# A change to a kernel

A Trainium2 kernel in raw Bass. Each change is traced through the code before it is run; then its result is given, and at the end why.

## The inputs

From the reference program:

~~~python
kernel_name = 'mk_flamingo_gated_d4_seqx_r4_3864b2'
~~~

The reference program's inputs, by name, type and shape:

~~~text
x: float32 [8, 256, 512]
ctx_2048: float32 [8, 256, 512]
g_xattn: float32 [4]
g_ffn: float32 [4]
L0_xattn_w: float32 [512]
L0_xattn_u: float32 [512]
L0_ffn_w_gate_up: float32 [2816, 512]
L0_ffn_w_down: float32 [512, 1408]
L0_ffn_norm_weight: float32 [512]
L1_xattn_Wq: float32 [512, 512]
L1_xattn_Wg: float32 [512, 512]
L1_xattn_bg: float32 [512]
L1_xattn_Wkv: float32 [1024, 512]
L1_xattn_Wo: float32 [512, 512]
L1_ffn_ln_gamma: float32 [512]
L1_ffn_ln_beta: float32 [512]
L1_ffn_spline_bases: float32 [64, 8, 16]
L1_ffn_spline_slopes: float32 [64, 8, 16]
L1_ffn_output_scale: float32 [64]
L2_xattn_time_decay: float32 [512]
L2_xattn_time_first: float32 [512]
L2_ffn_router_w: float32 [8, 512]
L2_ffn_down_w: float32 [8, 16, 512]
L2_ffn_up_w: float32 [8, 512, 16]
L3_xattn_decay: float32 []
L3_xattn_W_in: float32 [512, 512]
L3_xattn_b_in: float32 [512]
L3_xattn_W_out: float32 [512, 512]
L3_xattn_b_out: float32 [512]
L3_xattn_gamma: float32 [512]
L3_xattn_beta: float32 [512]
L3_ffn_Wq: float32 [512, 512]
L3_ffn_keys: float32 [4, 128, 2, 64]
L3_ffn_e_down: float32 [4096, 512]
L3_ffn_e_up: float32 [4096, 512]
~~~

## The kernel

This version passes the check below. Parts that the changes do not touch are left out, as marked.

~~~python
from contextlib import ExitStack
import concourse.bass as bass
from concourse import mybir
ALU = mybir.AluOpType
ACT = mybir.ActivationFunctionType
F32 = mybir.dt.float32
BF16 = mybir.dt.bfloat16
U32 = mybir.dt.uint32
AX = mybir.AxisListType
P = 128
B, T, D = 8, 256, 512
N = B * T
NT = N // P
DC = D // P
TB = T // P
# ... lines 16 to 19 left out
def here(i, h):
    return 2 * i + h + 3
def before(i, h):
    return 2 * i + h + 1
def both(i):
    return 2 * i + 4
class Phase:
# ... lines 27 to 29 left out
    def sb(self, name, shape, dt=F32):
        return self.ctx.enter_context(self.nc.sbuf_tensor(f"{self.name}_{name}", shape, dt))
    def ps(self, name, shape, dt=F32):
        return self.ctx.enter_context(self.nc.psum_tensor(f"{self.name}_{name}", shape, dt))
    def sem(self, name):
        s = self.ctx.enter_context(self.nc.semaphore(f"{self.name}_{name}"))
        self.sems.append(s)
        return s
    def pair_sem(self, name):
        s = self.sem(name)
        self.pairs.append(s)
        return s
# ... lines 42 to 52 left out
def row_stats(dve, stats, m, var, w1, w2, step, at):
    dve.tensor_tensor(w1, stats[:, :, 1], stats[:, :, 4], ALU.add).then_inc(step, 1)
    dve.tensor_tensor(w2, stats[:, :, 1], stats[:, :, 4], ALU.subtract).then_inc(step, 1)
# ... lines 56 to 62 left out
def rsqrt(dve, act_ask, act_said, asked, out, a, root, w, step, at):
    dve.wait_ge(step, at)
    dve.sem_inc(act_ask, 1)
    dve.wait_ge(act_said, asked)
    dve.reciprocal(out, root).then_inc(step, 1)
# ... lines 68 to 76 left out
def setup_phase(nc, R, A):
    ph = Phase(nc, "setup")
    g = ph.sb("g", [P, 8])
    x_in, g_in = [ph.sem(f"x_in{k}") for k in range(4)], ph.sem("g_in")
    zeroed, made, gated, stated = ph.sem("zeroed"), ph.sem("made"), ph.sem("gated"), ph.sem("stated")
    X, ident, identb, ones, tg, stats = R["X"], R["ident"], R["identb"], R["ones"], R["tg"], R["stats"]
    block = ph.start()
    QT = NT // 4
    @block.sync
    def _(sp):
        for k in range(4):
            sp.dma_start(X[:, k * QT:(k + 1) * QT, :],
                         A["x"].rearrange("(t p) c -> p t c", p=P)[:, k * QT:(k + 1) * QT, :]).then_inc(x_in[k], 16)
        sp.dma_start(g[:, 0:4], A["g_xattn"].partition_broadcast(P)).then_inc(g_in, 16)
        sp.dma_start(g[:, 4:8], A["g_ffn"].partition_broadcast(P)).then_inc(g_in, 16)
    @block.gpsimd
    def _(pool):
        pool.memset(ident[:, :], 0.0).then_inc(zeroed, 1)
        pool.memset(ones[:, :], 1.0).then_inc(made, 1)
        pool.memset(R["magic"][:, 0:1], MAGIC)
        pool.memset(R["magic"][:, 1:2], -MAGIC)
        pool.wait_ge(zeroed, 1)
        pool.affine_select(out=ident[:, :], in_=ident[:, :], compare_op=ALU.not_equal, fill=1.0, base=0,
                           pattern=[[-1, P]], channel_multiplier=1).then_inc(made, 1)
    @block.scalar
    def _(act):
        act.wait_ge(g_in, 32)
        act.activation(tg[:, :], g[:, :], ACT.Tanh).then_inc(gated, 1)
    @block.vector
    def _(dve):
        dve.wait_ge(made, 2)
        dve.tensor_copy(identb[:, :], ident[:, :]).then_inc(stated, 1)
        for k in range(4):
            dve.wait_ge(x_in[k], 16)
# ... lines 111 to 131 stand in the diff
    xn_ready, xn_used, k_ready = ph.pair_sem("xn_ready"), ph.pair_sem("xn_used"), ph.pair_sem("k_ready")
    o_ready, da_ready, de_ready, dg_ready, gc_ready = (ph.pair_sem(n) for n in ("o_ready", "da", "de", "dg", "gc"))
    a_ready, e_ready, g_ready, ev_ready = (ph.pair_sem(n) for n in ("a_ready", "e_ready", "g_ready", "ev_ready"))
# ... lines 135 to 141 stand in the diff
                     allow_slow_non_contiguous=True).then_inc(wu_in, 16)
# ... lines 143 to 184 stand in the diff
                    last = act.activation(a[h][:, c, :], a[h][:, c, :], ACT.Exp, bias=w[:, c:c + 1])
                last.then_inc(a_ready, 1)
                act.wait_ge(de_ready, here(i, h))
# ... lines 188 to 218 stand in the diff
        dve.wait_ge(step, n)
        dve.tensor_scalar(var[:, :], var[:, :], LN_EPS, None, ALU.add).then_inc(step, 1)
        n = rsqrt(dve, asked, rooted, 1, rstd[:, :], var[:, :], root[:, :], w1[:, :], step, n + 1)
        for h in range(2):
            dve.memset(o[h][:, :, 0:1], NEG).then_inc(step, 1)
            dve.memset(p[h][:, :, 0:1], 0.0).then_inc(step, 1)
            dve.memset(q[h][:, :, 0:1], 0.0).then_inc(step, 1)
        dve.wait_ge(wu_in, 32)
        if negate_exp:
            dve.wait_ge(w_ready, 1)
# ... lines 229 to 245 stand in the diff
                last.then_inc(o_ready, 1)
            for h in range(2):
                dve.wait_ge(o_ready, here(i, h))
                dve.tensor_tensor(a[h][:, :, :], o[h][:, :, 0:T], o[h][:, :, 1:T + 1], ALU.subtract).then_inc(da_ready, 1)
                dve.tensor_tensor(e[h][:, :, :], kT[h][:, :, :], o[h][:, :, 1:T + 1], ALU.subtract).then_inc(de_ready, 1)
            for h in range(2):
                dve.wait_ge(dg_ready, here(i, h))
# ... lines 253 to 290 stand in the diff
                dve.wait_ge(x_ready, here(i, h))
                for j in range(TB):
# ... lines 293 to 298 stand in the diff
    F = A["L0_ffn_w_downT"].shape[0]
    FC = F // P
    wgu, wd = ph.sb("wgu", [P, DC, 2 * F]), ph.sb("wd", [P, FC, D])
    junk = ph.sb("junk", [P, 2 * F], BF16)
    sums, tot, scale = ph.sb("sums", [P, DC + 1]), ph.sb("tot", [P, 2]), ph.sb("scale", [P, 2])
    s_ps = ph.ps("s_ps", [P, DC + 1])
    wgu_in, wd_in = [ph.sem(f"wgu_in{c}") for c in range(DC)], ph.sem("wd_in")
    summed, d_summed, added, step = ph.sem("summed"), ph.sem("d_summed"), ph.sem("added"), ph.sem("step")
    scaled, clipped, done = ph.sem("scaled"), ph.sem("clipped"), ph.sem("done")
    block = ph.start()
    parts = [(wgu[:, c, :], wgu_q[:, c, :], 0) for c in range(DC)] + [(wd[:, :, :], wd_q[:, :, :], 1)]
    @block.sync
    def _(sp):
        for c in range(DC):
            sp.dma_start(wgu[:, c, :], A["L0_ffn_w_gate_upT"][c * P:(c + 1) * P, :]).then_inc(wgu_in[c], 16)
        sp.dma_start(wd[:, :, :], A["L0_ffn_w_downT"].rearrange("(f p) n -> p f n", p=P)).then_inc(wd_in, 16)
    @block.tensor
    def _(pe):
        pe.wait_ge(summed, DC)
        pe.wait_ge(d_summed, 1)
        pe.matmul(s_ps[:, :], lhsT=R["ones"][:, :], rhs=sums[:, :], start=True, stop=True).then_inc(added, 1)
    @block.scalar
    def _(act):
        for c in range(DC):
            act.wait_ge(wgu_in[c], 16)
            if c:
                act.wait_ge(summed, c)
            act.activation(junk[:, :], wgu[:, c, :], ACT.Abs, accum_out=sums[:, c:c + 1]).then_inc(summed, 1)
        act.wait_ge(step, 5)
        for w, _, k in parts:
            act.activation(w, w, ACT.Identity, scale=scale[:, k:k + 1], bias=R["magic"][:, 0:1]).then_inc(scaled, 1)
        for n, (w, q, _) in enumerate(parts):
            act.wait_ge(clipped, n + 1)
# ... lines 332 to 338 left out
    def _(dve):
        dve.wait_ge(wd_in, 16)
        dve.tensor_reduce(sums[:, DC:DC + 1], wd[:, :, :].rearrange("p f n -> p (f n)"), AX.X, ALU.add,
                          apply_absolute_value=True).then_inc(d_summed, 1)
        dve.wait_ge(added, 1)
        dve.tensor_reduce(tot[:, 0:1], s_ps[:, 0:DC], AX.X, ALU.add).then_inc(step, 1)
        dve.tensor_copy(tot[:, 1:2], s_ps[:, DC:DC + 1]).then_inc(step, 1)
# ... lines 346 to 349 left out
        dve.reciprocal(scale[:, :], unit[:, 0:2]).then_inc(step, 1)
    ph.end()
def bitnet_phase(nc, R, A, wgu_q, wd_q, unit, gate):
    ph = Phase(nc, "L0f")
    X, identb, tg, stats, magic = R["X"], R["identb"], R["tg"], R["stats"], R["magic"]
    F = wd_q.shape[1] * P
    FC = F // P
    NP = NT // 2
    CH = [(j, min(512, F - j)) for j in range(0, F, 512)]
    NCH = len(CH)
    m, var, r1, r2, root, w1, w2 = (ph.sb(n, [P, NT]) for n in ("m", "var", "r1", "r2", "root", "w1", "w2"))
    nw = ph.sb("nw", [P, D])
    def two(n, shape, dt=F32):
        return [ph.sb(f"{n}{h}", shape, dt) for h in range(2)]
    xn, xq, xqT = two("xn", [P, D]), two("xq", [P, D], BF16), two("xqT", [P, DC, P], BF16)
    s = two("s", [P, 8])
    rl, hid = two("rl", [P, 512]), two("hid", [P, F])
    hq, hqT = two("hq", [P, F], BF16), two("hqT", [P, FC, P], BF16)
    x_ps = ph.ps("x_ps", [P, DC, P], BF16)
    g_ps, u_ps = [ph.ps(f"g_ps{k}", [P, 512]) for k in range(2)], [ph.ps(f"u_ps{k}", [P, 512]) for k in range(2)]
    h_ps = [ph.ps(f"h_ps{k}", [P, 8, P], BF16) for k in range(2)]
    o_ps = ph.ps("o_ps", [P, D])
    nw_in, step, asked, rooted = ph.sem("nw_in"), ph.sem("step"), ph.sem("asked"), ph.sem("rooted")
    xn_ready, xw_ready, am_ready, ac_ready, ar_ready, as_ready = (ph.pair_sem(n) for n in ("xn", "xw", "am", "ac", "ar", "as"))
    xm_ready, xq_ready, x_turned, xqT_ready = (ph.pair_sem(n) for n in ("xm", "xq", "x_turned", "xqT"))
    gu_ready, rl_ready, sq_ready, hid_ready = (ph.pair_sem(n) for n in ("gu", "rl", "sq", "hid"))
    hm_ready, c3_ready, hc_ready, hr_ready, hs_ready, hk_ready, hq_ready = (ph.pair_sem(n) for n in ("hm", "c3", "hc", "hr", "hs", "hk", "hq"))
    h_turned, hqT_ready, o_ready, x_ready, st_ready = (ph.pair_sem(n) for n in ("h_turned", "hqT", "o", "x", "st"))
# ... lines 378 to 382 left out
    def _(pe):
        def front(i):
            for h in range(2):
                pe.wait_ge(xq_ready, here(i, h))
                pe.wait_ge(xqT_ready, here(i, h) - 1)
                for c in range(DC):
                    last = pe.transpose(x_ps[:, c, :], xq[h][:, c * P:(c + 1) * P], identb[:, :])
                last.then_inc(x_turned, 1)
# ... lines 391 to 402 left out
        def down(i, h):
# ... lines 404 to 409 left out
            pe.wait_ge(x_ready, here(i, h) - 1)
# ... lines 411 to 413 left out
        front(0)
        up(0, 0)
        up(0, 1)
        front(1)
        with pe.Fori(0, NP - 2) as i:
# ... lines 419 to 421 left out
            front(i + 2)
# ... lines 423 to 430 left out
    def _(act):
        for n in range(2):
            act.wait_ge(asked, n + 1)
            act.activation(root[:, :], var[:, :], ACT.Sqrt).then_inc(rooted, 1)
        def used(i, h):
            return 1 if isinstance(i, int) and i == 0 else 2 * NCH * i - NCH * (1 - h) + 2
        def front(i):
            for h in range(2):
                act.wait_ge(x_turned, here(i, h))
                act.wait_ge(gu_ready, used(i, h))
                act.activation(xqT[h][:, :, :], x_ps[:, :, :], ACT.Copy).then_inc(xqT_ready, 1)
        def up(i, h):
            for j, (f0, fn) in enumerate(CH):
                k = NCH * h + j
                act.wait_ge(gu_ready, 2 * NCH * i + k + 3)
                act.activation(rl[k % 2][:, 0:fn], g_ps[k % 2][:, 0:fn], ACT.Relu).then_inc(rl_ready, 1)
                act.wait_ge(rl_ready, 2 * NCH * i + k + 3)
                act.activation(rl[k % 2][:, 0:fn], rl[k % 2][:, 0:fn], ACT.Square).then_inc(sq_ready, 1)
        def down(i, h):
            act.wait_ge(h_turned, here(i, h))
            act.wait_ge(o_ready, before(i, h))
            act.activation(hqT[h][:, 0:8, :], h_ps[0][:, :, :], ACT.Copy)
            act.activation(hqT[h][:, 8:FC, :], h_ps[1][:, 0:FC - 8, :], ACT.Copy).then_inc(hqT_ready, 1)
        front(0)
        up(0, 0)
        up(0, 1)
        front(1)
        with act.Fori(0, NP - 2) as i:
# ... lines 459 to 461 left out
            front(i + 2)
# ... lines 463 to 470 left out
    def _(pool):
        def round_hidden(i, h):
            pool.wait_ge(hk_ready, here(i, h))
            pool.wait_ge(h_turned, before(i, h))
            pool.tensor_tensor(hq[h][:, :], hid[h][:, :], magic[:, 1:2].to_broadcast([P, F]), ALU.add).then_inc(hq_ready, 1)
# ... lines 476 to 479 left out
    def _(dve):
# ... lines 481 to 485 left out
        n = rsqrt(dve, asked, rooted, 1, r1[:, :], var[:, :], root[:, :], w1[:, :], step, n + 2)
# ... lines 487 to 492 left out
        n = rsqrt(dve, asked, rooted, 2, r2[:, :], var[:, :], root[:, :], w1[:, :], step, n + 3)
        dve.wait_ge(step, n)
        dve.wait_ge(nw_in, 16)
        def front(i):
            for h in range(2):
                t = 2 * i + h
                dve.wait_ge(xm_ready, before(i, h))
                dve.tensor_scalar(xn[h][:, :], X[:, t, :], m[:, bass.ds(t, 1)], r1[:, bass.ds(t, 1)],
                                  ALU.subtract, ALU.mult).then_inc(xn_ready, 1)
            for h in range(2):
                dve.wait_ge(xn_ready, here(i, h))
                dve.tensor_tensor(xn[h][:, :], xn[h][:, :], nw[:, :], ALU.mult).then_inc(xw_ready, 1)
            for h in range(2):
                dve.wait_ge(xw_ready, here(i, h))
                dve.wait_ge(as_ready, before(i, h))
                dve.tensor_reduce(s[h][:, 0:1], xn[h][:, :], AX.X, ALU.max, apply_absolute_value=True).then_inc(am_ready, 1)
            for h in range(2):
                t = 2 * i + h
                dve.wait_ge(am_ready, here(i, h))
                dve.tensor_scalar(s[h][:, 0:1], s[h][:, 0:1], r2[:, bass.ds(t, 1)], 1e-5, ALU.mult, ALU.max).then_inc(ac_ready, 1)
            for h in range(2):
                dve.wait_ge(ac_ready, here(i, h))
                dve.reciprocal(s[h][:, 1:2], s[h][:, 0:1]).then_inc(ar_ready, 1)
            for h in range(2):
                t = 2 * i + h
                dve.wait_ge(ar_ready, here(i, h))
                dve.tensor_scalar(s[h][:, 1:2], s[h][:, 1:2], 127.0, r2[:, bass.ds(t, 1)], ALU.mult, ALU.mult).then_inc(as_ready, 1)
            for h in range(2):
                dve.wait_ge(as_ready, here(i, h))
                dve.tensor_scalar(xn[h][:, :], xn[h][:, :], s[h][:, 1:2], MAGIC, ALU.mult, ALU.add).then_inc(xm_ready, 1)
            for h in range(2):
                dve.wait_ge(xm_ready, here(i, h))
                dve.wait_ge(x_turned, before(i, h))
                dve.tensor_scalar(xq[h][:, :], xn[h][:, :], MAGIC, None, ALU.subtract).then_inc(xq_ready, 1)
# ... lines 527 to 550 left out
        def out(i, h):
            t = 2 * i + h
            dve.wait_ge(o_ready, here(i, h))
            dve.scalar_tensor_tensor(X[:, bass.ds(t, 1), :], o_ps[:, :].unsqueeze(1), s[h][:, 7:8], X[:, bass.ds(t, 1), :],
                                     ALU.mult, ALU.add).then_inc(x_ready, 1)
            dve.wait_ge(x_ready, here(i, h))
            dve.bn_stats(stats[:, t, :], X[:, t, :]).then_inc(st_ready, 1)
        dve.tensor_scalar(unit[:, 2:3], unit[:, 1:2], tg[:, gate:gate + 1], None, ALU.mult).then_inc(step, 1)
        dve.wait_ge(step, n + 1)
        front(0)
# ... lines 561 to 565 left out
        front(1)
        with dve.Fori(0, NP - 2) as i:
# ... lines 568 to 572 left out
            front(i + 2)
# ... lines 574 to 585 left out
def summary_phase(nc, R, A, KV):
    ph = Phase(nc, "L1s")
    W = ph.sb("W", [P, DC, 2 * D])
    HD = 32
    mask = ph.sb("mask", [P, P // HD, HD])
    def two(n, shape, dt=F32):
        return [ph.sb(f"{n}{h}", shape, dt) for h in range(2)]
    ct, e, k, v = two("ct", [P, DC, P]), two("e", [P, D]), two("k", [P, D]), two("v", [P, DC, 2, P])
    k_ps, v_ps = [ph.ps(f"k_ps{h}", [P, D]) for h in range(2)], [ph.ps(f"v_ps{h}", [P, D]) for h in range(2)]
    s_ps = [ph.ps(f"s_ps{g}", [P, 2, 2, P]) for g in range(2)]
    w_in, c_in = ph.sem("w_in"), [ph.sem(f"c_in{h}") for h in range(2)]
    masked, filled = ph.sem("masked"), ph.sem("filled")
    kv_ready, r_ready, e_ready, k_ready, v_ready, s_ready = (ph.pair_sem(n) for n in ("kv", "r", "e", "k", "v", "s"))
    KV_ready = ph.pair_sem("KV")
    block = ph.start()
    @block.sync
    def _(sp):
        sp.dma_start(W[:, :, :], A["L1_xattn_WkvT"].rearrange("(c p) n -> p c n", p=P)).then_inc(w_in, 16)
        ctxT = A["ctxT"].rearrange("(c p) n -> p c n", p=P)
        with sp.Fori(0, B) as i:
            for h in range(2):
                sp.wait_ge(kv_ready, before(i, h))
                sp.dma_start(ct[h][:, :, :], ctxT[:, :, bass.ds((TB * i + h) * P, P)]).then_inc(c_in[h], 16)
    @block.gpsimd
    def _(pool):
        pool.memset(mask[:, :, :], 1.0).then_inc(masked, 1)
        pool.wait_ge(masked, 1)
        pool.affine_select(out=mask[:, :, :], in_=mask[:, :, :], compare_op=ALU.is_ge, fill=0.0, base=0,
                           pattern=[[-HD, P // HD], [0, HD]], channel_multiplier=1).then_inc(masked, 1)
        pool.wait_ge(masked, 2)
        pool.affine_select(out=mask[:, :, :], in_=mask[:, :, :], compare_op=ALU.is_ge, fill=0.0, base=HD - 1,
                           pattern=[[HD, P // HD], [0, HD]], channel_multiplier=-1).then_inc(masked, 1)
        for h in range(2):
            pool.memset(v[h][:, :, 1, :], 1.0).then_inc(filled, 1)
    @block.tensor
    def _(pe):
        pe.wait_ge(w_in, 16)
        pe.wait_ge(filled, 2)
        with pe.Fori(0, B) as i:
            for h in range(2):
                pe.wait_ge(c_in[h], 16 * i + 16)
                pe.wait_ge(k_ready, before(i, h))
                pe.wait_ge(v_ready, before(i, h))
                for c in range(DC):
                    pe.matmul(k_ps[h][:, :], lhsT=ct[h][:, c, :], rhs=W[:, c, 0:D], start=(c == 0), stop=(c == DC - 1))
                for c in range(DC):
                    last = pe.matmul(v_ps[h][:, :], lhsT=ct[h][:, c, :], rhs=W[:, c, D:2 * D], start=(c == 0), stop=(c == DC - 1))
                last.then_inc(kv_ready, 1)
            for h in range(2):
                pe.wait_ge(k_ready, here(i, h))
                pe.wait_ge(v_ready, here(i, h))
            pe.wait_ge(KV_ready, before(i, 1))
            for g in range(DC):
                for h in range(2):
                    last = pe.matmul(s_ps[g // 2][:, g % 2, :, :], lhsT=k[h][:, g * P:(g + 1) * P], rhs=v[h][:, g, :, :],
                                     start=(h == 0), stop=(h == 1))
                if g % 2:
                    last.then_inc(s_ready, 1)
    @block.scalar
    def _(act):
        with act.Fori(0, B) as i:
            for h in range(2):
                act.wait_ge(kv_ready, here(i, h))
                act.wait_ge(k_ready, before(i, h))
                act.activation(e[h][:, :], k_ps[h][:, :], ACT.Relu, scale=-1.0).then_inc(r_ready, 1)
                act.wait_ge(s_ready, before(i, 1))
                act.activation(v[h][:, :, 0, :], v_ps[h][:, :].rearrange("p (g e) -> p g e", g=DC), ACT.Copy).then_inc(v_ready, 1)
                act.wait_ge(r_ready, here(i, h))
                act.activation(e[h][:, :], e[h][:, :], ACT.Exp, scale=-1.0).then_inc(e_ready, 1)
    @block.vector
    def _(dve):
        dve.wait_ge(masked, 3)
        with dve.Fori(0, B) as i:
            for h in range(2):
                dve.wait_ge(e_ready, here(i, h))
                dve.wait_ge(s_ready, before(i, 1))
                dve.scalar_tensor_tensor(k[h][:, :], k_ps[h][:, :], 0.0, e[h][:, :], ALU.max, ALU.add).then_inc(k_ready, 1)
            for g in range(2):
                dve.wait_ge(s_ready, here(i, g))
                dve.tensor_tensor(KV[:, bass.ds(4 * i + 2 * g, 2), :].rearrange("p a (b n) -> p (a b) n", b=2),
                                  s_ps[g][:, :, :, :].rearrange("p a b n -> p (a b) n"),
                                  mask[:, :, :].rearrange("p a b -> p (a b)").unsqueeze(1).to_broadcast([P, 4, P]),
                                  ALU.mult).then_inc(KV_ready, 1)
    ph.end()
def linear_attention_phase(nc, R, A, KV, gate):
    ph = Phase(nc, "L1x")
    X, ident, tg, stats = R["X"], R["ident"], R["tg"], R["stats"]
    NP = B // 2
# ... lines 674 to 676 left out
    m, var, rstd, root, w1, w2 = (ph.sb(n, [P, NT]) for n in ("m", "var", "rstd", "root", "w1", "w2"))
    def two(n, shape, dt=F32):
        return [ph.sb(f"{n}{h}", shape, dt) for h in range(2)]
    xn, xT, kv = two("xn", [P, TB, D]), two("xT", [P, DC, T]), two("kv", [P, DC, 2, P])
    e, q, sg, dn, ag = two("e", [P, DC, T]), two("q", [P, DC, T]), two("sg", [P, DC, T]), two("dn", [P, DC, T]), two("ag", [P, DC, T])
    t_ps = [ph.ps(f"t_ps{j}", [P, DC, P]) for j in range(TB)]
    q_ps, g_ps, n_ps = (ph.ps(n, [P, DC, T]) for n in ("q_ps", "g_ps", "n_ps"))
    w_in, step, asked, rooted = ph.sem("w_in"), ph.sem("step"), ph.sem("asked"), ph.sem("rooted")
    xn_ready, x_turned, xT_ready, kv_ready = (ph.pair_sem(n) for n in ("xn", "x_turned", "xT", "kv"))
    qp_ready, gp_ready, r_ready, e_ready, q_ready, sg_ready = (ph.pair_sem(n) for n in ("qp", "gp", "r", "e", "q", "sg"))
    nd_ready, dn_ready, ng_ready, rd_ready, ag_ready = (ph.pair_sem(n) for n in ("nd", "dn", "ng", "rd", "ag"))
    o_ready, x_ready, st_ready = (ph.pair_sem(n) for n in ("o", "x", "st"))
# ... lines 689 to 702 left out
    def _(pe):
        def turn(i, h):
            pe.wait_ge(xn_ready, here(i, h))
            for j in range(TB):
                for c in range(DC):
                    last = pe.transpose(t_ps[j][:, c, :], xn[h][:, j, c * P:(c + 1) * P], ident[:, :])
            last.then_inc(x_turned, 1)
        def project(i, h):
            pe.wait_ge(xT_ready, here(i, h))
            pe.wait_ge(dn_ready, here(i, h) - 1)
            for o in range(DC):
                for c in range(DC):
                    last = pe.matmul(q_ps[:, o, :], lhsT=Wq[:, c, o * P:(o + 1) * P], rhs=xT[h][:, c, :],
                                     start=(c == 0), stop=(c == DC - 1))
            last.then_inc(qp_ready, 1)
            pe.wait_ge(sg_ready, here(i, h) - 1)
            for o in range(DC):
                for c in range(DC):
                    last = pe.matmul(g_ps[:, o, :], lhsT=Wg[:, c, o * P:(o + 1) * P], rhs=xT[h][:, c, :],
                                     start=(c == 0), stop=(c == DC - 1))
            last.then_inc(gp_ready, 1)
# ... lines 724 to 793 left out
    def _(dve):
# ... lines 795 to 800 left out
        def normalise(i, h):
            dve.wait_ge(x_turned, before(i, h))
            for j in range(TB):
                t = (2 * i + h) * TB + j
                last = dve.tensor_scalar(xn[h][:, j, :], X[:, t, :], m[:, bass.ds(t, 1)], rstd[:, bass.ds(t, 1)],
                                         ALU.subtract, ALU.mult)
            last.then_inc(xn_ready, 1)
# ... lines 808 to 844 left out
def linker(eng, sem, at=0):
# ... lines 846 to 852 left out
def spline_phase(nc, R, A, gate):
    ph = Phase(nc, "L1f")
    X, ident, ones, tg, stats = R["X"], R["ident"], R["ones"], R["tg"], R["stats"]
    NTL, NCL, SL, GR = 64, 8, 8, 16
    NP = NT // 2
    BIG = 1e30
    TW = 2 * SL * GR + 3
    m, var, v0, r1, r2, root, w1, w2 = (ph.sb(n, [P, NT]) for n in ("m", "var", "v0", "r1", "r2", "root", "w1", "w2"))
    keep, shift = ph.sb("keep", [P, NT]), ph.sb("shift", [P, NT])
# ... lines 862 to 873 left out
    s_ps, mm_ps = ph.ps("s_ps", [P, D]), ph.ps("mm_ps", [NTL, 2, P])
# ... lines 875 to 877 left out
    step, chain, asked, rooted = ph.sem("step"), ph.sem("chain"), ph.sem("asked"), ph.sem("rooted")
# ... lines 879 to 884 left out
    put_ready, x_ready, st_ready = ph.pair_sem("put"), ph.pair_sem("x"), ph.pair_sem("st")
# ... lines 886 to 1064 left out
def experts_phase(nc, R, A, gate):
    ph = Phase(nc, "L2f")
    X, ident, tg, stats = R["X"], R["ident"], R["tg"], R["stats"]
    E, I = 8, 16
    EI = E * I
    NP = NT // 2
    m, var, rstd, root, w1, w2 = (ph.sb(n, [P, NT]) for n in ("m", "var", "rstd", "root", "w1", "w2"))
    W, up = ph.sb("W", [P, DC, EI + E]), ph.sb("up", [P, D])
    H, LG = ph.sb("H", [P, NT, EI]), ph.sb("LG", [P, NT, E])
    MX, WT, FI, K1, MK, RM = ph.sb("MX", [P, NT]), ph.sb("WT", [P, NT, E]), ph.sb("FI", [P, E]), ph.sb("K1", [P, NT, E]), ph.sb("MK", [P, NT, E]), ph.sb("RM", [P, NT, E])
    def two(n, shape):
        return [ph.sb(f"{n}{h}", shape) for h in range(2)]
    xn, xT, a, aT = two("xn", [P, D]), two("xT", [P, DC, P]), two("a", [P, EI]), two("aT", [P, P])
    t_ps = [ph.ps(f"t_ps{h}", [P, DC, P]) for h in range(2)]
# ... lines 1079 to 1081 left out
    w_in, step, chain, asked, rooted, iota_made = (ph.sem(n) for n in ("w_in", "step", "chain", "asked", "rooted", "iota"))
    xn_ready, turned, xT_ready, h_ready, H_ready, LG_ready = (ph.pair_sem(n) for n in ("xn", "turned", "xT", "h", "H", "LG"))
    ex_asked, ex_ready = ph.sem("ex_asked"), ph.sem("ex")
    a_ready, a_turned, aT_ready, o_ready, x_ready, st_ready = (ph.pair_sem(n) for n in ("a", "a_turned", "aT", "o", "x", "st"))
# ... lines 1086 to 1193 left out
def decay_phase(nc, R, A, gate, x_dram):
    ph = Phase(nc, "L3x")
    X, ident, ones, tg, stats = R["X"], R["ident"], R["ones"], R["tg"], R["stats"]
    NP = NT // 2
    m, var, rstd, root, w1, w2 = (ph.sb(n, [P, NT]) for n in ("m", "var", "rstd", "root", "w1", "w2"))
# ... lines 1199 to 1207 left out
    s_ps, t_ps, m_ps, p_ps = ph.ps("s_ps", [B, D]), ph.ps("t_ps", [P, DC, B]), ph.ps("m_ps", [P, DC, B]), ph.ps("p_ps", [B, D])
    b_ps = [ph.ps(f"b_ps{h}", [P, D]) for h in range(2)]
    c_in, w_in, v_in, d_in = [ph.sem(f"c_in{k}") for k in range(2)], ph.sem("w_in"), ph.sem("v_in"), ph.sem("d_in")
    step, chain, asked, rooted, kept, sel_made, wsel_made = (ph.sem(n) for n in ("step", "chain", "asked", "rooted", "kept", "sel", "wsel"))
    summed, copied, turned, turned_back, mixed, mixed_back, proj, proj_back = (ph.sem(n) for n in ("summed", "copied", "turned", "turned_back", "mixed", "mixed_back", "proj", "proj_back"))
    spread, SB_ready = ph.pair_sem("spread"), ph.pair_sem("SB")
    y_ready, y_stat, z_ready, zg_ready, xb_ready, x_ready = (ph.pair_sem(n) for n in ("y", "y_stat", "z", "zg", "xb", "x"))
# ... lines 1215 to 1235 left out
    def _(pool):
        pool.memset(sel[:, :, :], 0.0).then_inc(sel_made, 1)
        pool.wait_ge(sel_made, 1)
        pool.affine_select(out=sel[:, :, :], in_=sel[:, :, :], compare_op=ALU.not_equal, fill=1.0, base=0,
                           pattern=[[-1, B], [0, P]], channel_multiplier=1).then_inc(sel_made, 1)
# ... lines 1241 to 1347 left out
def route_phase(nc, R, A, name, x_dram, xT, TR):
    ph = Phase(nc, name)
    ident, ones = R["ident"], R["ones"]
    NP = NT // 2
    HD, NK, KB = 4, 128, 8
# ... lines 1353 to 1355 left out
    m, var, rstd, root, w1, w2 = (ph.sb(n, [P, NT]) for n in ("m", "var", "rstd", "root", "w1", "w2"))
    Wq, Kd = ph.sb("Wq", [P, DC, D]), ph.sb("Kd", [P, HD, 2 * NK])
    def two(n, shape, dt=F32):
        return [ph.sb(f"{n}{h}", shape, dt) for h in range(2)]
    xn, qT, sims = two("xn", [P, D]), two("qT", [P, HD, P]), two("sims", [P, 2 * HD, NK])
    best, at = two("best", [P, 2 * HD, KB]), two("at", [P, 2 * HD, KB], U32)
    sums, fin, pk = two("sums", [P, HD, KB, KB]), two("fin", [P, HD, KB]), two("pk", [P, HD, KB], U32)
    I, FW, PK = ph.sb("I", [P, 2, NT, S]), ph.sb("FW", [P, NT, S]), ph.sb("PK", [P, NT, S])
    PH = ph.sb("PH", [P, NT, S])
    kio, sec, M = ph.sb("kio", [P, KB]), ph.sb("sec", [P, 1]), ph.sb("M", [P, NT * S, KB])
    t_ps = [ph.ps(f"t_ps{h}", [P, DC, P]) for h in range(2)]
    q_ps = [ph.ps(f"q_ps{h}", [P, HD, P]) for h in range(2)]
    s_ps = [ph.ps(f"s_ps{h}", [P, 2 * HD, NK]) for h in range(2)]
    x_in, w_in, k_in, zeroed, io_made = [ph.sem(f"x_in{k}") for k in range(4)], ph.sem("w_in"), ph.sem("k_in"), ph.sem("zeroed"), ph.sem("io")
    step, chain, asked, rooted = ph.sem("step"), ph.sem("chain"), ph.sem("asked"), ph.sem("rooted")
    xn_ready, turned, xT_ready, q_ready, qT_ready, s_ready, sims_ready = (ph.pair_sem(n) for n in ("xn", "turned", "xT", "q", "qT", "s", "sims"))
# ... lines 1372 to 1434 left out
    def _(dve):
# ... lines 1436 to 1446 left out
        def normalise(t, h):
            dve.tensor_scalar(xn[h][:, :], X8[:, t, :], m[:, bass.ds(t, 1)], rstd[:, bass.ds(t, 1)],
                              ALU.subtract, ALU.mult).then_inc(xn_ready, 1)
# ... lines 1450 to 1514 left out
def retrieve_phase(nc, R, A, name, x_dram, xT, TR, gate, out):
    ph = Phase(nc, name)
# ... lines 1517 to 1519 left out
    NP = EB // 2
    GR = CH // 4 // EB
    def two(n, shape, dt=F32):
        return [ph.sb(f"{n}{h}", shape, dt) for h in range(2)]
    G = ph.sb("G", [P, 2, EB, CH])
# ... lines 1525 to 1533 left out
    oh_ready, g_ready, G_ready = (ph.pair_sem(n) for n in ("oh", "g", "G"))
    xr_in, summed, y_ready, stored = ph.sem("xr_in"), ph.sem("summed"), ph.sem("y"), ph.sem("stored")
# ... lines 1536 to 1559 left out
    def weigh(pe, i, h):
        pe.wait_ge(oh_ready, here(i, h))
        pe.wait_ge(G_ready, before(i, h))
        for g in range(GR):
            last = pe.matmul(g_ps[h][:, g, :], lhsT=oh2[h][:, g, :], rhs=oh1[h][:, g, :], start=True, stop=True)
        last.then_inc(g_ready, 1)
# ... lines 1566 to 1595 left out
    def keep(act, i, q, k, h):
        act.wait_ge(g_ready, here(i, h))
        act.activation(G[:, q % 2, :, :].rearrange("p e (a l) -> p a e l", a=4)[:, :, :, bass.ds((2 * k + h) * GR, GR)],
                       g_ps[h][:, :, :].rearrange("p g (a e) -> p a e g", a=4), ACT.Copy).then_inc(G_ready, 1)
# ... lines 1600 to 1646 left out
    ph = Phase(nc, "store")
# ... lines 1648 to 1655 left out
def build(nc, A, out):
    with ExitStack() as ctx:
        def sb(name, shape, dt=F32):
            return ctx.enter_context(nc.sbuf_tensor(name, shape, dt))
        R = {"ident": sb("ident", [P, P]), "identb": sb("identb", [P, P], BF16),
# ... lines 1661 to 1663 left out
        with nc.sbuf_tensor("X", [P, NT, D], F32) as X:
# ... lines 1665 to 1668 left out
            if FIRST <= 2 <= LAST:
                F = A["L0_ffn_w_downT"].shape[0]
                with nc.sbuf_tensor("wgu_q", [P, DC, 2 * F], BF16) as wgu_q, nc.sbuf_tensor("wd_q", [P, F // P, D], BF16) as wd_q, \
                        nc.sbuf_tensor("unit", [P, 3], F32) as unit:
                    ternary_phase(nc, R, A, wgu_q, wd_q, unit)
                    bitnet_phase(nc, R, A, wgu_q, wd_q, unit, 4)
            if FIRST <= 3 <= LAST:
                with nc.sbuf_tensor("KV", [P, B * DC, 2 * P], F32) as KV:
# ... lines 1677 to 1688 left out
        if LAST == 8:
            if FIRST == 8:
                x7 = A["x"]
            with nc.sbuf_tensor("xT", [P, DC, 4, NT * 32], F32) as xT, nc.sbuf_tensor("TR", [P, 3, NT * 32], F32) as TR:
# ... lines 1693 to 1726 left out
    arrays, A = {}, {}
# ... lines 1728 to 1730 left out
        A[name] = nc.dram_tensor(f"in_{name}", a.shape, mybir.dt.from_np(a.dtype), kind="ExternalInput").ap()
# ... lines 1732 to 1735 left out
~~~

## The check

Each version is built for the chip and then run in the instruction-level simulator with its race detector on. The run must end, and the outputs must be finite and agree with the reference within bounds. A version can fail by a data race, a semaphore race, a deadlock, NaN or inf, wrong values, a read of memory that it has not written, or a refusal by the build. The simulator fills memory that was never written with NaN and refuses most reads of bytes that still belong to an earlier tile.

## Change 1, to the kernel above

~~~diff
--- before.py
+++ after.py
@@ -111,21 +111,22 @@
             with dve.Fori(k * QT, (k + 1) * QT) as t:
                 dve.bn_stats(stats[:, t, :], X[:, t, :]).then_inc(stated, 1)
     ph.end()
-def wkv_phase(nc, R, A, name, gate, w_name, u_name, negate_exp):
+def wkv_phase(nc, R, A, name, gate, w_name, u_name, negate_exp, KV=None):
     ph = Phase(nc, name)
     X, ident, tg, stats = R["X"], R["ident"], R["tg"], R["stats"]
     NP = B // 2
+    HD = 32
     m, var, rstd, root, w1, w2 = (ph.sb(n, [P, NT]) for n in ("m", "var", "rstd", "root", "w1", "w2"))
     w, u = ph.sb("w", [P, DC]), ph.sb("u", [P, DC])
     def two(n, shape):
         return [ph.sb(f"{n}{h}", shape) for h in range(2)]
-    xn = two("xn", [P, TB, D])
-    kT, vT = two("kT", [P, DC, T]), two("vT", [P, DC, T])
+    xn = ph.sb("xn", [P, TB, D])
+    V = ph.sb("V", [P, 4, DC, T])
+    kT = two("kT", [P, DC, T])
     o, p, q = (two(n, [P, DC, T + 1]) for n in "opq")
     a, e, g = two("a", [P, DC, T]), two("e", [P, DC, T]), two("g", [P, DC, T])
-    ev, num, r, tt = two("ev", [P, DC, T]), two("num", [P, DC, T]), two("r", [P, DC, T]), two("tt", [P, DC, T])
-    k_ps = [ph.ps(f"k_ps{j}", [P, DC, P]) for j in range(4)]
-    y_ps = [ph.ps(f"y_ps{j}", [P, DC, P]) for j in range(4)]
+    den, num, r = two("den", [P, DC, T]), two("num", [P, DC, T]), two("r", [P, DC, T])
+    t_ps = [ph.ps(f"t_ps{j}", [P, DC, P]) for j in range(TB)]
     wu_in, v_in = ph.sem("wu_in"), [ph.pair_sem(f"v_in{h}") for h in range(2)]
     step, asked, rooted, w_ready = ph.sem("step"), ph.sem("asked"), ph.sem("rooted"), ph.sem("w_ready")
     inited = ph.sem("inited")
@@ -135,7 +136,18 @@
     pq_ready, qv_ready, num_ready, den_ready = (ph.pair_sem(n) for n in ("pq", "qv", "num", "den"))
     ln_ready, r_ready, t_ready, r2_ready, yd_ready = (ph.pair_sem(n) for n in ("ln", "r", "t", "r2", "yd"))
     y_ready, yT_ready, x_ready, st_ready = (ph.pair_sem(n) for n in ("y", "yT", "x", "st"))
+    if KV is not None:
+        W, mask = ph.sb("W", [P, DC, 2 * D]), ph.sb("mask", [P, P // HD, HD])
+        ct, se, sk, sv = two("ct", [P, DC, P]), two("se", [P, D]), two("sk", [P, D]), two("sv", [P, DC, 2, P])
+        k_ps, v_ps = [ph.ps(f"k_ps{h}", [P, D]) for h in range(2)], [ph.ps(f"v_ps{h}", [P, D]) for h in range(2)]
+        s_ps = [ph.ps(f"s_ps{g}", [P, 2, 2, P]) for g in range(2)]
+        W_in, c_in = ph.sem("W_in"), [ph.sem(f"c_in{h}") for h in range(2)]
+        masked, filled = ph.sem("masked"), ph.sem("filled")
+        kv_ready, sr_ready, se_ready, sk_ready, sv_ready, s_ready = (ph.pair_sem(n) for n in ("kv", "sr", "se", "sk", "sv", "s"))
+        KV_ready = ph.pair_sem("KV")
     block = ph.start()
+    def slot(i, h):
+        return (i % 2) * 2 + h
     @block.sync
     def _(sp):
         sp.dma_start(w[:, :], A[w_name].rearrange("(c p) -> p c", p=P),
@@ -143,42 +155,98 @@
         sp.dma_start(u[:, :], A[u_name].rearrange("(c p) -> p c", p=P),
                      allow_slow_non_contiguous=True).then_inc(wu_in, 16)
         ctxT = A["ctxT"].rearrange("(c p) n -> p c n", p=P)
-        with sp.Fori(0, NP) as i:
+        def load_v(i, h):
+            sp.dma_start(V[:, slot(i, h), :, :], ctxT[:, :, bass.ds((2 * i + h) * T, T)]).then_inc(v_in[h], 16)
+        def load_ct(b, j):
+            sp.wait_ge(kv_ready, before(b, j))
+            sp.dma_start(ct[j][:, :, :], ctxT[:, :, bass.ds((TB * b + j) * P, P)]).then_inc(c_in[j], 16)
+        for h in range(2):
+            load_v(0, h)
+        if KV is not None:
+            sp.dma_start(W[:, :, :], A["L1_xattn_WkvT"].rearrange("(c p) n -> p c n", p=P)).then_inc(W_in, 16)
+        with sp.Fori(0, NP - 1) as i:
             for h in range(2):
                 sp.wait_ge(y_ready, before(i, h))
-                sp.dma_start(vT[h][:, :, :], ctxT[:, :, bass.ds((2 * i + h) * T, T)]).then_inc(v_in[h], 16)
+                sp.wait_ge(v_in[h], 16 * i + 18)
+                load_v(i + 1, h)
+            if KV is not None:
+                for b in (2 * i, 2 * i + 1):
+                    for j in range(TB):
+                        load_ct(b, j)
+        if KV is not None:
+            for b in (B - 2, B - 1):
+                for j in range(TB):
+                    load_ct(b, j)
     @block.tensor
     def _(pe):
-        with pe.Fori(0, NP) as i:
+        def turn(i, again):
             for h in range(2):
                 pe.wait_ge(xn_ready, here(i, h))
-                pe.wait_ge(k_ready, before(i, h))
+                pe.wait_ge(k_ready, here(i, h) - 1)
+                pe.wait_ge(x_ready, 2 * i if again else 2)
                 for j in range(TB):
                     for c in range(DC):
-                        last = pe.transpose(k_ps[2 * h + j][:, c, :], xn[h][:, j, c * P:(c + 1) * P], ident[:, :])
+                        last = pe.transpose(t_ps[j][:, c, :], xn[:, j, c * P:(c + 1) * P], ident[:, :])
                 last.then_inc(xn_used, 1)
+        def turn_back(i, fronts):
             for h in range(2):
                 pe.wait_ge(y_ready, here(i, h))
-                pe.wait_ge(x_ready, before(i, h))
+                pe.wait_ge(k_ready, both(fronts))
+                pe.wait_ge(x_ready, here(i, h) - 1)
                 for j in range(TB):
                     for c in range(DC):
-                        last = pe.transpose(y_ps[2 * h + j][:, c, :], tt[h][:, c, j * P:(j + 1) * P], ident[:, :])
+                        last = pe.transpose(t_ps[j][:, c, :], num[h][:, c, j * P:(j + 1) * P], ident[:, :])
                 last.then_inc(yT_ready, 1)
+        def project(b, j):
+            if KV is None:
+                return
+            pe.wait_ge(c_in[j], 16 * b + 16)
+            pe.wait_ge(sk_ready, before(b, j))
+            pe.wait_ge(sv_ready, before(b, j))
+            for c in range(DC):
+                pe.matmul(k_ps[j][:, :], lhsT=ct[j][:, c, :], rhs=W[:, c, 0:D], start=(c == 0), stop=(c == DC - 1))
+            for c in range(DC):
+                last = pe.matmul(v_ps[j][:, :], lhsT=ct[j][:, c, :], rhs=W[:, c, D:2 * D], start=(c == 0), stop=(c == DC - 1))
+            last.then_inc(kv_ready, 1)
+        def add_up(b):
+            if KV is None:
+                return
+            for j in range(2):
+                pe.wait_ge(sk_ready, here(b, j))
+                pe.wait_ge(sv_ready, here(b, j))
+            pe.wait_ge(KV_ready, before(b, 1))
+            for g_ in range(DC):
+                for j in range(2):
+                    last = pe.matmul(s_ps[g_ // 2][:, g_ % 2, :, :], lhsT=sk[j][:, g_ * P:(g_ + 1) * P], rhs=sv[j][:, g_, :, :],
+                                     start=(j == 0), stop=(j == 1))
+                if g_ % 2:
+                    last.then_inc(s_ready, 1)
+        def finish(i, fronts):
+            project(2 * i, 0)
+            project(2 * i, 1)
+            project(2 * i + 1, 0)
+            add_up(2 * i)
+            turn_back(i, fronts)
+            project(2 * i + 1, 1)
+            add_up(2 * i + 1)
+        if KV is not None:
+            pe.wait_ge(W_in, 16)
+            pe.wait_ge(filled, 2)
+        turn(0, False)
+        with pe.Fori(0, NP - 1) as i:
+            turn(i + 1, True)
+            finish(i, i + 1)
+        finish(NP - 1, NP - 1)
     @block.scalar
     def _(act):
-        act.wait_ge(wu_in, 32)
-        if negate_exp:
-            act.activation(w[:, :], w[:, :], ACT.Exp).then_inc(w_ready, 1)
-        act.wait_ge(asked, 1)
-        act.activation(root[:, :], var[:, :], ACT.Sqrt).then_inc(rooted, 1)
-        act.wait_ge(inited, 1)
-        with act.Fori(0, NP) as i:
+        def take(i):
             for h in range(2):
                 act.wait_ge(xn_used, here(i, h))
-                act.wait_ge(g_ready, before(i, h))
+                act.wait_ge(pq_ready, before(i, h))
                 for j in range(TB):
-                    last = act.activation(kT[h][:, :, j * P:(j + 1) * P], k_ps[2 * h + j][:, :, :], ACT.Copy)
+                    last = act.activation(kT[h][:, :, j * P:(j + 1) * P], t_ps[j][:, :, :], ACT.Copy)
                 last.then_inc(k_ready, 1)
+        def weigh(i):
             for h in range(2):
                 act.wait_ge(da_ready, here(i, h))
                 for c in range(DC):
@@ -188,31 +256,85 @@
                 act.activation(e[h][:, :, :], e[h][:, :, :], ACT.Exp).then_inc(e_ready, 1)
                 act.wait_ge(gc_ready, here(i, h))
                 act.activation(g[h][:, :, :], g[h][:, :, :], ACT.Exp).then_inc(g_ready, 1)
+        def invert(i):
             for h in range(2):
                 act.wait_ge(den_ready, here(i, h))
                 act.wait_ge(yd_ready, before(i, h))
-                act.activation(r[h][:, :, :], g[h][:, :, :], ACT.Ln).then_inc(ln_ready, 1)
+                act.activation(r[h][:, :, :], den[h][:, :, :], ACT.Ln).then_inc(ln_ready, 1)
+            for h in range(2):
                 act.wait_ge(ln_ready, here(i, h))
                 act.activation(r[h][:, :, :], r[h][:, :, :], ACT.Exp, scale=-1.0).then_inc(r_ready, 1)
+        def context(b, j):
+            if KV is None:
+                return
+            act.wait_ge(kv_ready, here(b, j))
+            act.wait_ge(sk_ready, before(b, j))
+            act.activation(se[j][:, :], k_ps[j][:, :], ACT.Relu, scale=-1.0).then_inc(sr_ready, 1)
+            act.wait_ge(s_ready, before(b, 1))
+            act.activation(sv[j][:, :, 0, :], v_ps[j][:, :].rearrange("p (g e) -> p g e", g=DC), ACT.Copy).then_inc(sv_ready, 1)
+            act.wait_ge(sr_ready, here(b, j))
+            act.activation(se[j][:, :], se[j][:, :], ACT.Exp, scale=-1.0).then_inc(se_ready, 1)
+        act.wait_ge(wu_in, 32)
+        if negate_exp:
+            act.activation(w[:, :], w[:, :], ACT.Exp).then_inc(w_ready, 1)
+        act.wait_ge(asked, 1)
+        act.activation(root[:, :], var[:, :], ACT.Sqrt).then_inc(rooted, 1)
+        act.wait_ge(inited, 1)
+        take(0)
+        weigh(0)
+        with act.Fori(0, NP - 1) as i:
+            take(i + 1)
+            context(2 * i, 0)
+            invert(i)
+            context(2 * i, 1)
+            weigh(i + 1)
+            context(2 * i + 1, 0)
+            context(2 * i + 1, 1)
+        context(B - 2, 0)
+        invert(NP - 1)
+        context(B - 2, 1)
+        context(B - 1, 0)
+        context(B - 1, 1)
     @block.gpsimd
     def _(pool):
-        with pool.Fori(0, NP) as i:
+        if KV is not None:
+            pool.memset(mask[:, :, :], 1.0).then_inc(masked, 1)
+            pool.wait_ge(masked, 1)
+            pool.affine_select(out=mask[:, :, :], in_=mask[:, :, :], compare_op=ALU.is_ge, fill=0.0, base=0,
+                               pattern=[[-HD, P // HD], [0, HD]], channel_multiplier=1).then_inc(masked, 1)
+            pool.wait_ge(masked, 2)
+            pool.affine_select(out=mask[:, :, :], in_=mask[:, :, :], compare_op=ALU.is_ge, fill=0.0, base=HD - 1,
+                               pattern=[[HD, P // HD], [0, HD]], channel_multiplier=-1).then_inc(masked, 1)
+            for h in range(2):
+                pool.memset(sv[h][:, :, 1, :], 1.0).then_inc(filled, 1)
+        def bonus(i):
             for h in range(2):
                 pool.wait_ge(o_ready, here(i, h))
                 pool.wait_ge(k_ready, here(i, h))
-                pool.wait_ge(t_ready, before(i, h))
                 pool.tensor_tensor(g[h][:, :, :], kT[h][:, :, :], o[h][:, :, 0:T], ALU.subtract).then_inc(dg_ready, 1)
+        def add_v(i):
             for h in range(2):
                 pool.wait_ge(v_in[h], 16 * i + 18)
                 pool.wait_ge(e_ready, here(i, h))
-                pool.wait_ge(pq_ready, before(i, h))
-                pool.tensor_tensor(ev[h][:, :, :], e[h][:, :, :], vT[h][:, :, :], ALU.mult).then_inc(ev_ready, 1)
-            for h in range(2):
-                pool.wait_ge(pq_ready, here(i, h))
-                pool.wait_ge(yd_ready, before(i, h))
-                pool.tensor_tensor(num[h][:, :, :], q[h][:, :, 0:T], vT[h][:, :, :], ALU.mult).then_inc(qv_ready, 1)
-                pool.wait_ge(qv_ready, here(i, h))
-                pool.tensor_tensor(num[h][:, :, :], p[h][:, :, 0:T], num[h][:, :, :], ALU.subtract).then_inc(num_ready, 1)
+                pool.wait_ge(gc_ready, here(i, h))
+                pool.tensor_tensor(kT[h][:, :, :].unsqueeze(1), e[h][:, :, :].unsqueeze(1), V[:, bass.ds(slot(i, h), 1), :, :],
+                                   ALU.mult).then_inc(ev_ready, 1)
+        def numerator(i, h):
+            pool.wait_ge(pq_ready, here(i, h))
+            pool.wait_ge(yT_ready, before(i, h))
+            pool.tensor_tensor(num[h][:, :, :].unsqueeze(1), q[h][:, :, 0:T].unsqueeze(1), V[:, bass.ds(slot(i, h), 1), :, :],
+                               ALU.mult).then_inc(qv_ready, 1)
+            pool.wait_ge(qv_ready, here(i, h))
+            pool.tensor_tensor(num[h][:, :, :], p[h][:, :, 0:T], num[h][:, :, :], ALU.subtract).then_inc(num_ready, 1)
+        bonus(0)
+        add_v(0)
+        with pool.Fori(0, NP - 1) as i:
+            numerator(i, 0)
+            bonus(i + 1)
+            numerator(i, 1)
+            add_v(i + 1)
+        numerator(NP - 1, 0)
+        numerator(NP - 1, 1)
     @block.vector
     def _(dve):
         n = row_stats(dve, stats, m[:, :], var[:, :], w1[:, :], w2[:, :], step, 0)
@@ -229,17 +351,17 @@
             dve.tensor_scalar(w[:, :], w[:, :], -1.0, None, ALU.mult).then_inc(step, 1)
         dve.wait_ge(step, n + 6 + int(negate_exp))
         dve.sem_inc(inited, 1)
-        with dve.Fori(0, NP) as i:
-            for h in range(2):
-                dve.wait_ge(xn_used, before(i, h))
+        def normalise(i):
+            for h in range(2):
+                dve.wait_ge(xn_used, here(i, h) - 1)
                 for j in range(TB):
                     t = (2 * i + h) * TB + j
-                    last = dve.tensor_scalar(xn[h][:, j, :], X[:, t, :], m[:, bass.ds(t, 1)], rstd[:, bass.ds(t, 1)],
+                    last = dve.tensor_scalar(xn[:, j, :], X[:, t, :], m[:, bass.ds(t, 1)], rstd[:, bass.ds(t, 1)],
                                              ALU.subtract, ALU.mult)
                 last.then_inc(xn_ready, 1)
+        def front(i):
             for h in range(2):
                 dve.wait_ge(k_ready, here(i, h))
-                dve.wait_ge(dg_ready, before(i, h))
                 for c in range(DC):
                     last = dve.tensor_tensor_scan(o[h][:, c, 1:T + 1], w[:, c:c + 1].to_broadcast([P, T]),
                                                   kT[h][:, c, :], NEG, ALU.add, ALU.max)
@@ -253,38 +375,42 @@
                 for c in range(DC):
                     last = dve.tensor_scalar(g[h][:, c, :], g[h][:, c, :], u[:, c:c + 1], EXP_MAX, ALU.add, ALU.min)
                 last.then_inc(gc_ready, 1)
+        def sums(i):
             for h in range(2):
                 dve.wait_ge(a_ready, here(i, h))
                 dve.wait_ge(ev_ready, here(i, h))
                 dve.wait_ge(num_ready, before(i, h))
                 for c in range(DC):
-                    dve.tensor_tensor_scan(p[h][:, c, 1:T + 1], a[h][:, c, :], ev[h][:, c, :], 0.0, ALU.mult, ALU.add)
+                    dve.tensor_tensor_scan(p[h][:, c, 1:T + 1], a[h][:, c, :], kT[h][:, c, :], 0.0, ALU.mult, ALU.add)
                     last = dve.tensor_tensor_scan(q[h][:, c, 1:T + 1], a[h][:, c, :], e[h][:, c, :], 0.0, ALU.mult, ALU.add)
                 last.then_inc(pq_ready, 1)
             for h in range(2):
                 dve.wait_ge(pq_ready, here(i, h))
                 dve.wait_ge(g_ready, here(i, h))
-                dve.tensor_tensor(g[h][:, :, :], q[h][:, :, 0:T], g[h][:, :, :], ALU.add).then_inc(den_ready, 1)
+                dve.tensor_tensor(den[h][:, :, :], q[h][:, :, 0:T], g[h][:, :, :], ALU.add).then_inc(den_ready, 1)
+        def invert(i):
             for h in range(2):
                 dve.wait_ge(r_ready, here(i, h))
-                dve.wait_ge(yT_ready, before(i, h))
-                dve.tensor_tensor(tt[h][:, :, :], g[h][:, :, :], r[h][:, :, :], ALU.mult).then_inc(t_ready, 1)
+                dve.tensor_tensor(den[h][:, :, :], den[h][:, :, :], r[h][:, :, :], ALU.mult).then_inc(t_ready, 1)
             for h in range(2):
                 dve.wait_ge(t_ready, here(i, h))
-                dve.scalar_tensor_tensor(r[h][:, :, :], tt[h][:, :, :], -2.0, r[h][:, :, :], ALU.add, ALU.mult).then_inc(r2_ready, 1)
+                dve.scalar_tensor_tensor(r[h][:, :, :], den[h][:, :, :], -2.0, r[h][:, :, :], ALU.add, ALU.mult).then_inc(r2_ready, 1)
+        def result(i):
             for h in range(2):
                 dve.wait_ge(r2_ready, here(i, h))
                 dve.wait_ge(num_ready, here(i, h))
-                dve.tensor_tensor(tt[h][:, :, :], num[h][:, :, :], r[h][:, :, :], ALU.mult).then_inc(yd_ready, 1)
+                dve.tensor_tensor(num[h][:, :, :], num[h][:, :, :], r[h][:, :, :], ALU.mult).then_inc(yd_ready, 1)
             for h in range(2):
                 dve.wait_ge(yd_ready, here(i, h))
                 dve.wait_ge(v_in[h], 16 * i + 18)
-                dve.tensor_tensor(tt[h][:, :, :], vT[h][:, :, :], tt[h][:, :, :], ALU.subtract).then_inc(y_ready, 1)
+                dve.tensor_tensor(num[h][:, :, :].unsqueeze(1), V[:, bass.ds(slot(i, h), 1), :, :],
+                                  num[h][:, :, :].unsqueeze(1), ALU.subtract).then_inc(y_ready, 1)
+        def add_to_x(i):
             for h in range(2):
                 dve.wait_ge(yT_ready, here(i, h))
                 for j in range(TB):
                     t = (2 * i + h) * TB + j
-                    last = dve.scalar_tensor_tensor(X[:, t, :], y_ps[2 * h + j][:, :, :].rearrange("p c n -> p (c n)"),
+                    last = dve.scalar_tensor_tensor(X[:, t, :], t_ps[j][:, :, :].rearrange("p c n -> p (c n)"),
                                                     tg[:, gate:gate + 1], X[:, t, :], ALU.mult, ALU.add)
                 last.then_inc(x_ready, 1)
             for h in range(2):
@@ -293,6 +419,48 @@
                     t = (2 * i + h) * TB + j
                     last = dve.bn_stats(stats[:, t, :], X[:, t, :])
                 last.then_inc(st_ready, 1)
+        def context(b, j):
+            if KV is None:
+                return
+            dve.wait_ge(se_ready, here(b, j))
+            dve.wait_ge(s_ready, before(b, 1))
+            dve.scalar_tensor_tensor(sk[j][:, :], k_ps[j][:, :], 0.0, se[j][:, :], ALU.max, ALU.add).then_inc(sk_ready, 1)
+        def keep(b):
+            if KV is None:
+                return
+            for g_ in range(2):
+                dve.wait_ge(s_ready, here(b, g_))
+                dve.tensor_tensor(KV[:, bass.ds(4 * b + 2 * g_, 2), :].rearrange("p a (b n) -> p (a b) n", b=2),
+                                  s_ps[g_][:, :, :, :].rearrange("p a b n -> p (a b) n"),
+                                  mask[:, :, :].rearrange("p a b -> p (a b)").unsqueeze(1).to_broadcast([P, 4, P]),
+                                  ALU.mult).then_inc(KV_ready, 1)
+        if KV is not None:
+            dve.wait_ge(masked, 3)
+        normalise(0)
+        front(0)
+        with dve.Fori(0, NP - 1) as i:
+            normalise(i + 1)
+            sums(i)
+            context(2 * i, 0)
+            front(i + 1)
+            context(2 * i, 1)
+            invert(i)
+            context(2 * i + 1, 0)
+            result(i)
+            keep(2 * i)
+            add_to_x(i)
+            context(2 * i + 1, 1)
+            keep(2 * i + 1)
+        sums(NP - 1)
+        context(B - 2, 0)
+        context(B - 2, 1)
+        invert(NP - 1)
+        context(B - 1, 0)
+        result(NP - 1)
+        keep(B - 2)
+        add_to_x(NP - 1)
+        context(B - 1, 1)
+        keep(B - 1)
     ph.end()
 def ternary_phase(nc, R, A, wgu_q, wd_q, unit):
     ph = Phase(nc, "ternary")
~~~

### Trace

**Step 1. The hunks, in diff order.**
- Signature: `KV=None` and an unused `HD`.
- Tiles: one `xn`; `V` with 4 slots replaces `vT`; `den` replaces `ev` and `tt`; `t_ps` (2 tiles) replaces 8 PSUM tiles.
- An `if KV is not None` set of tiles and semaphores; `slot(i, h)`.
- SP: `load_v(0, h)` ahead of the loop, then trips to `NP - 1` with waits on `y_ready` and `v_in`.
- PE: `turn` and `turn_back` share `t_ps`, with waits on `k_ready` and `x_ready`.
- ACT: `take`, `weigh`, `invert` become staggered functions; `take` waits on `pq_ready`; Ln reads `den`.
- Pool: `bonus`, `add_v` (product into `kT`), `numerator`, with V slots.
- DVE: the same stagger; the result goes into `num`; no `dg_ready` wait before the scan.
- Loop tails for the last trip.

**Step 2. Is the KV branch live?** The diff touches neither `build` nor `summary_phase`. The calls of `wkv_phase` are left out, but they are unchanged and predate the new last parameter, so `KV` is None. `project`, `add_up`, `context`, `keep` and `load_ct` do nothing. Only the staggered scan matters.

**Step 3. Space.** In bytes per partition, the changed tiles were `xn` 8192, `kT` 8192, `vT` 8192 and four pairs 32768, which is 57344. They are now 4096 + 8192 + 16384 + 24576 = 53248. PSUM drops from eight 2 KiB banks to two. Both shrink.

**Step 4. Counting.** With a base of 2 in pair semaphores (implied by `before(0, 0)` = 1 and `here(0, 0)` = 3), `here(i, h)` is completion of (i, h), `here - 1` is everything earlier, and `both(i)` is both halves. The setup of that base is left out. NP = 4.

**Step 5. Can `t_ps` be overwritten before it is read?** Four uses share it.
- `turn(i, h)` waits `k_ready >= here(i, h) - 1`, so the previous `take` is out. In the loop, `turn(i + 1, True)` waits `x_ready >= 2 * (i + 1)`. For i = 0 that is 2, no addition yet. For i = 1 it is 4, both halves of `add_to_x(0)`. For i = 2 it is 6, both halves of trip 1.
- `turn_back(i, i + 1)` waits `k_ready >= both(i + 1)`: 6, 8, 10, so the ACT copies of trip i + 1 are done. It also waits `x_ready >= here(i, h) - 1`, so half 0 is added before half 1 is written. The tail `finish(NP - 1, NP - 1)` waits for 10 = 2 + 8.

Each tile fills one bank, and every PE write is thus held from the ACT and DVE reads. No bank conflict is left.

**Step 6. Single `xn`.** `normalise` waits `xn_used >= here(i, h) - 1`. For (0, 1) that is 3, after `turn(0, 0)`. For (1, 0) it is 4, both turns of trip 0. The PE read always precedes the overwrite.

**Step 7. `kT` with two meanings.** `add_v` overwrites k with e·v. Readers of k: the scan, closed by `o_ready` in Pool's own `bonus`; the `de` subtraction, closed by `e_ready`; Pool's `bonus`, closed through `gc_ready`, since DVE waits on `dg_ready` before it. The product is read by `sums`, after `ev_ready`. `take(i + 1)` waits `pq_ready >= before(i + 1, h)`, equal to `here(i, h)`, which the last q scan raises after the p scans. The Trainium skill states that VectorE's queue is strict FIFO and describes a drain before the next op, and the kept `last.then_inc` idiom leans on the same thing. Both meanings stay apart.

**Step 8. Is g overwritten before `den` reads it?** `bonus(i + 1)` writes `g[h]` with no wait on `den_ready`. It waits `o_ready >= here(i + 1, h)`, raised by a DVE scan in `front(i + 1)`, which follows both `den` additions of `sums(i)` in the same FIFO. The order rests on that drain, as with every multi-instruction `last`. ACT's Ln now reads `den`, so g has no later reader.

**Step 9. The removed `dg_ready` wait.** `front(i + 1)` overwrites `o`, read by `bonus(i)`. `dve.wait_ge(dg_ready, here(i, h))` inside `front(i)` already saw that read finish.

**Step 10. `den`, `r`, `num`, `p`, `q`, `e`.**
- DVE overwrites `den` only after `r_ready`, hence after Ln.
- Ln of i + 1 waits `yd_ready` of i, the last use of `r`.
- `numerator(i, h)` waits `yT_ready >= before(i, h)`, so PE has read `num`.
- `sums` waits `num_ready` of the trip before, so Pool has read `p` and `q`.
- `e` is rewritten after `sums` has seen `ev_ready`, which covers Pool's read.

In-place steps on `num` are chained by `qv_ready`, `num_ready`, `yd_ready` and `y_ready`.

**Step 11. V slots.** Slots run 0/1, 2/3, 0/1, 2/3. `load_v(i + 1)` waits `y_ready >= before(i, h)`: for i = 1 that is trip 0, whose slot it reuses, and y follows Pool's two reads. `sp.wait_ge(v_in[h], 16 * i + 18)` reads 18 at i = 0, the base plus one transfer, so two transfers never share the count in flight. This guards exactly the danger the Trainium skill gives for intermediate DMA counts. `numerator` has no wait of its own, but `add_v(i)` on the same engine had it.

**Step 12. Does a circle form?** Trip i:
- DVE `normalise(i + 1, 1)` needs `turn(i + 1, 0)`, which needs only takes of i and additions of i − 1.
- `turn(i + 1, 1)` needs `take(i + 1, 0)`, which needs `sums(i, 0)`; DVE gets there without it.
- `sums(i)` needs `weigh(i)` and `add_v(i)`, from the trip before.
- `front(i + 1)` needs `take(i + 1)` and Pool's `bonus(i + 1)`, behind `numerator(i, 0)`, which needs `pq_ready(i, 0)` and an old `yT_ready`.
- ACT's `invert(i)` comes before `weigh(i + 1)` and needs only `den_ready` and an old `yd_ready`.
- `result(i)` needs `numerator(i, 1)`, after `bonus(i + 1)`.
- `turn_back` and `add_to_x` alternate by half.

The start has `front(0)`, `bonus(0)`, `weigh(0)` and `add_v(0)` in a line; the tail runs sums, numerators, invert, result, `finish`. No circle.

**Step 13. Operands and values.** `unsqueeze(1)` gives [P, 1, 4, 256] against `V[:, bass.ds(slot, 1), :, :]`: equal shapes, three free dims, which the three 3-D patterns of a tensor_tensor can hold. Pool touches only SBUF. All tiles start at partition 0. `(i % 2)` of a loop value is the one construct without a sure printed precedent. The algebra holds: r becomes −1/den, so V − (p − qV)(−1/den) equals (p + gV)/(q + g), as before.

**Step 14. Weighing.** The riskiest access is the write of g in `bonus(i + 1)`, closed by `pool.wait_ge(o_ready, here(i, h))` behind the `den` additions in the DVE queue. Sharing `t_ps` is closed by `pe.wait_ge(k_ready, here(i, h) - 1)`, `pe.wait_ge(k_ready, both(fronts))` and the two `x_ready` waits. No fault was found; a small doubt stays on the modulo index in the build. The forecast is that it passes.

Verdict before the run: it passes the check (chance of passing: 87 in 100).

### Result

The version passed the check.

## Why change 1 passed

A near version failed with a semaphore race:

~~~text
SemaphoreRace: Pool (I-571) waits for semaphore $110 L0x_v_in0 >= 18, which can be met by SP (I-288) (incremented it to 18) and also by SP (I-318) (incremented it to 34): on hardware the wait may pass after either.
~~~

From that version to this one:

~~~diff
--- before.py
+++ after.py
@@ -168,4 +168,5 @@
             for h in range(2):
                 sp.wait_ge(y_ready, before(i, h))
+                sp.wait_ge(v_in[h], 16 * i + 18)
                 load_v(i + 1, h)
             if KV is not None:
@@ -179,9 +180,9 @@
     @block.tensor
     def _(pe):
-        def turn(i):
+        def turn(i, again):
             for h in range(2):
                 pe.wait_ge(xn_ready, here(i, h))
                 pe.wait_ge(k_ready, here(i, h) - 1)
-                pe.wait_ge(x_ready, before(i, 1))
+                pe.wait_ge(x_ready, 2 * i if again else 2)
                 for j in range(TB):
                     for c in range(DC):
@@ -232,7 +233,7 @@
             pe.wait_ge(W_in, 16)
             pe.wait_ge(filled, 2)
-        turn(0)
+        turn(0, False)
         with pe.Fori(0, NP - 1) as i:
-            turn(i + 1)
+            turn(i + 1, True)
             finish(i, i + 1)
         finish(NP - 1, NP - 1)
~~~

The easiest place to break was the count on `v_in[h]`. `load_v(0, h)` is issued before the loop. In the first trip `sp.wait_ge(y_ready, before(i, h))` asks for 1 and then 2 (h = 0 and 1), which the starting value 2 already meets. Without another wait, `load_v(1, h)` would be issued while the first transfer is still in flight, and both raise `v_in[h]`.

That is the near version's message: `v_in0 >= 18` "can be met by SP (I-288) (incremented it to 18) and also by SP (I-318) (incremented it to 34)". The two are likely `load_v(0, 0)` and `load_v(1, 0)`, and the Pool wait is likely the one in `add_v(0)`. The rule is the checker's. The Trainium skill's DMA page gives the same danger: with two DMAs in flight on one semaphore, early engine completions of the later one can fill the count.

The added `sp.wait_ge(v_in[h], 16 * i + 18)` asks for 18, 34 and 50, so each transfer is complete before the next on that semaphore starts.

The same revision relaxed `turn`. The old `before(i, 1)` gives 4 for `turn(1)`. That needs both additions of trip 0, which need `turn_back(0)`, queued behind `turn(1)` on PE. By the code, the near version would also have hung there; its message reports only the race. `2 * i` asks for 2 there.

On a chip. No chip run of this version is shown, and a pass in the simulator leaves that open.

The trace in hindsight. Step 11 decided it: it read 18 as "the base plus one transfer" and tied the SP wait to the DMA count danger. Step 5 recounts correctly: `x_ready` 2, 4, 6 and `k_ready` 6, 8, 10. So do the bytes of step 3, 57344 and 53248.

Step 8 is false in "The order rests on that drain": the Trainium skill calls the drain a start-to-start gap, not a fence, and says an op that is not held starts earlier. What the skill supports is strict FIFO on VectorE, with the `den` additions queued ahead of the scan that raises `o_ready`. Step 7 leans on the same drain for its p and q scans, with the same correction. Step 1 calls `HD` unused, but the `if KV is not None` branch reads it for `mask`; with KV None that branch is off.

Step 4 rested on a left-out base of 2; the message's 18 and 34 agree with it. Step 2 rested on left-out calls. The pass settles step 13's doubt about `(i % 2)` for the build and simulator.

To carry over. When a load is hoisted ahead of a loop so that two loads can be in flight on one semaphore, and a wait asks for the first load's count alone, check that the issuing queue waits for the first load's full count before it issues the second, or that the second is ordered after every wait that counts the first; a buffer-free wait that passes in the first trip does not do this.
